# DLRM top tower: embedding lookups, pairwise dot products, three-layer scoring MLP

A Trainium2 kernel in raw Bass, and a series of changes to it. Each change is traced through the code, then its result is given.

The kernel scores 512 samples in four tiles of 128. Gathers fill `rows` for most fields, while the last seven fields are looked up by one-hot matmuls against tables split into three bf16 parts. The tensor engine turns `rows` in lots of four slots into `turned[0]` and `turned[1]`. The vector engine copies even lots, batches and chunks and the scalar engine the odd ones, while counting semaphores such as `lot_turned`, `lot_even_kept` and `lot_odd_kept` order the engines. At the checked shapes `LOTS` is 5 (`EVEN` 3, `ODD` 2), `BATCHES` is 7 and `chunk_batches` is [2, 4, 7].

## The inputs

The reference program's inputs, by name, type and shape:

~~~text
r_dense_features: float32 [512, 128]
ids: int32 [512, 26]
tbl_0: float32 [125000, 128]
tbl_1: float32 [1000, 128]
tbl_2: float32 [1250, 128]
tbl_3: float32 [1250, 128]
tbl_4: float32 [12500, 128]
tbl_5: float32 [1000, 128]
tbl_6: float32 [1250, 128]
tbl_7: float32 [12500, 128]
tbl_8: float32 [1000, 128]
tbl_9: float32 [12500, 128]
tbl_10: float32 [1250, 128]
tbl_11: float32 [12500, 128]
tbl_12: float32 [12500, 128]
tbl_13: float32 [12500, 128]
tbl_14: float32 [12500, 128]
tbl_15: float32 [12500, 128]
tbl_16: float32 [12500, 128]
tbl_17: float32 [1000, 128]
tbl_18: float32 [1000, 128]
tbl_19: float32 [1000, 128]
tbl_20: float32 [1000, 128]
tbl_21: float32 [1000, 128]
tbl_22: float32 [1000, 128]
tbl_23: float32 [1000, 128]
tbl_24: float32 [1000, 128]
tbl_25: float32 [1000, 128]
W_top1: float32 [607, 512]
b_top1: float32 [512]
W_top2: float32 [512, 256]
b_top2: float32 [256]
W_top3: float32 [256, 1]
~~~

## The kernel

This version passes the check below.

~~~python
from contextlib import ExitStack
import numpy as np
import concourse.bass as bass
from concourse import mybir
F32 = mybir.dt.float32
BF16 = mybir.dt.bfloat16
F16 = mybir.dt.float16
I32 = mybir.dt.int32
U32 = mybir.dt.uint32
ALU = mybir.AluOpType
ACT = mybir.ActivationFunctionType
P = 128
PER_BANK = 4
QUADRANT = 32
GROUPS = P // QUADRANT
def build_dlrm_tower(nc, dense, ids, tables, w_top1, b_top1, w_top2, b_top2, w_top3, out):
    B, D = dense.shape
    F = ids.shape[1]
    H1, H2 = w_top2.shape
    TILES = B // P
    PICKED = 7
    SLOTS = F + 1
    ROWS = SLOTS - PICKED
    LOTS = -(-ROWS // PER_BANK)
    QUADS = P // GROUPS
    PER_GRAM_BANK = QUADS // 2
    COLUMNS = SLOTS - 1
    PAIRS = SLOTS * (SLOTS - 1) // 2
    CHUNKS = -(-PAIRS // P)
    M1, M2 = H1 // P, H2 // P
    LAST = TILES - 1
    PAIRS0 = D
    DENSE1 = PAIRS0 + PAIRS
    VECTORS = M1 + 2 * M2
    picked = tables[F - PICKED:]
    CELLS = 8
    TABLE_P = picked[0].shape[0] // CELLS
    TABLE_BUFS = 3
    assert D == P and B == TILES * P and CHUNKS == 3 and M1 == 4 and M2 == 2 and B == 512
    assert w_top1.shape[0] == DENSE1 + D
    assert all(t.shape[0] == TABLE_P * CELLS <= 2048 for t in picked) and TABLE_P <= P
    def lot(k):
        return range(PER_BANK * k, min(PER_BANK * (k + 1), ROWS))
    pair_place = [sum(COLUMNS - k for k in range(c)) for c in range(COLUMNS)]
    chunk_rows = [min(P, PAIRS - P * c) for c in range(CHUNKS)]
    BATCHES = -(-COLUMNS // GROUPS)
    batch_columns = [range(GROUPS * k, min(GROUPS * (k + 1), COLUMNS)) for k in range(BATCHES)]
    chunk_batches = [1 + max(k for k in range(BATCHES) if pair_place[batch_columns[k][0]] < P * (c + 1))
                     for c in range(CHUNKS)]
    early = [list(range(LOTS * x // (PICKED - 1), LOTS * (x + 1) // (PICKED - 1))) for x in range(PICKED - 1)] + [[]]
    dense_v = dense.rearrange("(p t) d -> p t d", t=TILES)
    ids_v = ids.rearrange("(p t) f -> p t f", t=TILES)
    out_v = out.rearrange("(p t) o -> p (t o)", t=TILES)
    with ExitStack() as ctx:
        def sb(name, shape, dt=F32):
            return ctx.enter_context(nc.sbuf_tensor(name, shape, dt))
        def ps(name, shape):
            return ctx.enter_context(nc.psum_tensor(name, shape, F32))
        def sem(name):
            return ctx.enter_context(nc.semaphore(name))
        ident = sb("ident", [P, P])
        index = sb("index", [P, TILES, F], I32)
        rows = sb("rows", [P, TILES, ROWS, D])
        feat = sb("feat", [P, TILES, P, SLOTS + 1])
        dense_t = sb("dense_t", [P, TILES, P])
        picked_ids = sb("picked_ids", [P, TILES, PICKED])
        id_rows = sb("id_rows", [PICKED, B], F16)
        spread = sb("spread", [PICKED, PICKED, TABLE_P], F16)
        row_number = sb("row_number", [TABLE_P, CELLS])
        id_wide = sb("id_wide", [TABLE_P, 2, B], F16)
        one_hot = sb("one_hot", [TABLE_P, 2, CELLS, B], BF16)
        table = sb("table", [TABLE_P, TABLE_BUFS, CELLS * D])
        beyond = sb("beyond", [TABLE_P, CELLS * D])
        high = sb("high", [TABLE_P, 2, CELLS * D], BF16)
        mid = sb("mid", [TABLE_P, 2, CELLS * D], BF16)
        low = sb("low", [TABLE_P, 2, CELLS * D], BF16)
        gram = sb("gram", [P, COLUMNS, QUADS])
        pairs = sb("pairs", [QUADS, GROUPS, PAIRS])
        pairs_t = sb("pairs_t", [P, CHUNKS, P])
        h1 = sb("h1", [P, M1, P])
        h2 = sb("h2", [P, M2, P])
        w1_pairs = sb("w1_pairs", [P, CHUNKS, H1])
        w1_dense2 = sb("w1_dense2", [P, 2, H1])
        w1_dense = sb("w1_dense", [P, H1])
        w2 = sb("w2", [P, M1, H2])
        vectors = sb("vectors", [VECTORS, P])
        columns = sb("columns", [P, VECTORS])
        scores = sb("scores", [P, TILES])
        turned = [ps(f"turned{i}", [P, PER_BANK, P]) for i in range(2)]
        product = [ps(f"product{i}", [P, PER_GRAM_BANK, QUADRANT]) for i in range(2)]
        quad = [ps(f"quad{i}", [P, PER_BANK, GROUPS, QUADRANT]) for i in range(2)]
        late = ps("late", [P, 512])
        first = ps("first", [P, 512])
        id_wide_ps = [late, first]
        looked_up = [quad[i][:].rearrange("p a j s -> p (a j s)") for i in range(2)]
        pairs_ps = [product[0][:, 0:4, :].rearrange("p a b -> p (a b)"),
                    product[1][:, 0:4, :].rearrange("p a b -> p (a b)"), late[:, 0:P]]
        h1_ps = [[first[:, P * m:P * (m + 1)] for m in range(M1)]] * LAST + [
            [first[:, 0:P], first[:, P:2 * P], turned[1][:, 0, :], turned[1][:, 1, :]]]
        h1_starts = [(0,)] * LAST + [(0, 2)]
        h2_ps = [[late[:, P * m:P * (m + 1)] for m in range(M2)]] * LAST + [
            [late[:, 0:P], product[1][:, 0:4, :].rearrange("p a b -> p (a b)")]]
        h2_starts = [(0,)] * LAST + [(0, 1)]
        score_ps = late[:, 0:1]
        index_loaded = sem("index_loaded")
        dense_loaded = sem("dense_loaded")
        table_loaded = [sem(f"table_loaded{x}") for x in range(PICKED)]
        lot_gathered = [[sem(f"lot_gathered{t}_{k}") for k in range(LOTS)] for t in range(TILES)]
        w1_pairs_loaded = sem("w1_pairs_loaded")
        w1_dense_loaded = sem("w1_dense_loaded")
        w2_loaded = sem("w2_loaded")
        vectors_loaded = sem("vectors_loaded")
        ident_zeroed = sem("ident_zeroed")
        ident_ready = sem("ident_ready")
        row_number_ready = sem("row_number_ready")
        picked_ids_ready = sem("picked_ids_ready")
        id_rows_made = sem("id_rows_made")
        id_rows_kept = sem("id_rows_kept")
        spread_ready = sem("spread_ready")
        id_wide_made = sem("id_wide_made")
        id_wide_kept = sem("id_wide_kept")
        one_hot_made = sem("one_hot_made")
        high_made = sem("high_made")
        beyond_made = sem("beyond_made")
        mid_made = sem("mid_made")
        low_made = sem("low_made")
        looked_up_made = sem("looked_up_made")
        looked_up_kept = sem("looked_up_kept")
        w1_summed = sem("w1_summed")
        product_zeroed = sem("product_zeroed")
        columns_turned = sem("columns_turned")
        columns_ready = sem("columns_ready")
        lot_turned = sem("lot_turned")
        lot_even_kept = sem("lot_even_kept")
        lot_odd_kept = sem("lot_odd_kept")
        product_made = sem("product_made")
        product0_kept = sem("product0_kept")
        product1_kept = sem("product1_kept")
        quads_turned = sem("quads_turned")
        quads_even_kept = sem("quads_even_kept")
        quads_odd_kept = sem("quads_odd_kept")
        pairs_turned = sem("pairs_turned")
        pairs_even_kept = sem("pairs_even_kept")
        pairs_odd_kept = sem("pairs_odd_kept")
        h1_made = sem("h1_made")
        h1_kept = sem("h1_kept")
        h1_top_kept = sem("h1_top_kept")
        h2_made = sem("h2_made")
        h2_kept = sem("h2_kept")
        h2_top_kept = sem("h2_top_kept")
        score_made = sem("score_made")
        score_kept = sem("score_kept")
        stored = sem("stored")
        block = ctx.enter_context(nc.Block())
        EVEN, ODD = (LOTS + 1) // 2, LOTS // 2
        EVEN_B, ODD_B = (BATCHES + 1) // 2, BATCHES // 2
        EVEN_C, ODD_C = (CHUNKS + 1) // 2, CHUNKS // 2
        def keep_lot(copy, tile, k):
            s = lot(k)
            return copy(feat[:, tile, :, s[0]:s[-1] + 1].rearrange("d b s -> d s b"),
                        turned[k % 2][:, 0:len(s), :])
        def keep_product(copy, k):
            q = slice(PER_GRAM_BANK * k, PER_GRAM_BANK * (k + 1))
            return copy(gram[:, :, q].rearrange("p c q -> p q c"), product[k][:, :, 0:COLUMNS])
        def keep_batch(copy, k):
            for i, c in enumerate(batch_columns[k]):
                last = copy(pairs[:, :, pair_place[c]:pair_place[c] + COLUMNS - c],
                            quad[k % 2][QUADS * i:QUADS * (i + 1), k // 2, :, c + 1:SLOTS])
            return last
        def load_table(eng, x):
            eng.dma_start(table[:, x % TABLE_BUFS, :],
                          picked[x].rearrange("(p c) d -> p (c d)", c=CELLS)).then_inc(table_loaded[x], 16)
        @block.sync
        def _(sp):
            sp.dma_start(index[:], ids_v).then_inc(index_loaded, 16)
            load_table(sp, 1)
            load_table(sp, 2)
            sp.dma_start(rows[:, :, 0, :], dense_v).then_inc(dense_loaded, 16)
            at = 0
            for v, m in [(b_top1, M1), (b_top2, M2), (w_top3, M2)]:
                flat = v.rearrange("n o -> (n o)") if len(v.shape) == 2 else v
                sp.dma_start(vectors[at:at + m, :],
                             flat.rearrange("(m p) -> m p", m=m)).then_inc(vectors_loaded, 16)
                at += m
            for x in range(TABLE_BUFS, PICKED):
                sp.wait_ge(beyond_made, x - TABLE_BUFS + 1)
                load_table(sp, x)
            for c, row in enumerate([0, DENSE1]):
                sp.dma_start(w1_dense2[:, c, :], w_top1[row:row + D, :]).then_inc(w1_dense_loaded, 16)
            sp.dma_start(w2[:], w_top2.rearrange("(c p) n -> p c n", p=P)).then_inc(w2_loaded, 16)
            for c, n in enumerate(chunk_rows):
                row = PAIRS0 + P * c
                sp.dma_start(w1_pairs[0:n, c, :], w_top1[row:row + n, :]).then_inc(w1_pairs_loaded, 16)
            sp.wait_ge(score_kept, TILES)
            sp.dma_start(out_v, scores[:]).then_inc(stored, 16)
            sp.wait_ge(stored, 16)
        @block.gpsimd
        def _(pool):
            pool.wait_ge(ident_zeroed, 1)
            nc.gpsimd.affine_select(out=ident[:], in_=ident[:], compare_op=ALU.not_equal, fill=1.0, base=0,
                                    pattern=[[-1, P]], channel_multiplier=1).then_inc(ident_ready, 1)
            nc.gpsimd.iota(row_number[:], pattern=[[1, CELLS]], base=0, channel_multiplier=CELLS,
                           allow_small_or_imprecise_dtypes=True).then_inc(row_number_ready, 1)
            pool.wait_ge(index_loaded, 16)
            for tile in range(TILES):
                for s in range(1, ROWS):
                    nc.gpsimd.indirect_dma_start(
                        out=rows[:, tile, s, :], out_offset=None, in_=tables[s - 1],
                        in_offset=bass.IndirectOffsetOnAxis(ap=index[:, tile, s - 1:s].bitcast(U32), axis=0),
                    ).then_inc(lot_gathered[tile][s // PER_BANK], 16)
        @block.tensor
        def _(pe):
            pe.wait_ge(ident_ready, 1)
            pe.wait_ge(picked_ids_ready, 1)
            for tile in range(TILES):
                mm = pe.transpose(late[0:PICKED, P * tile:P * (tile + 1)], picked_ids[:, tile, :], ident[:])
            mm.then_inc(id_rows_made, 1)
            def widen(x):
                if x >= 2:
                    pe.wait_ge(id_wide_kept, x - 1)
                pe.matmul(id_wide_ps[x % 2][0:TABLE_P, :], spread[:, x, :], id_rows[:],
                          start=True, stop=True).then_inc(id_wide_made, 1)
            def look_up(x):
                if x >= 2:
                    pe.wait_ge(looked_up_kept, x - 1)
                for n, (part, made) in enumerate([(high, high_made), (mid, mid_made), (low, low_made)]):
                    pe.wait_ge(made, x + 1)
                    for c in range(CELLS):
                        if n == 0:
                            pe.wait_ge(one_hot_made, CELLS * x + c + 1)
                        mm = pe.matmul(looked_up[x % 2], part[:, x % 2, D * c:D * (c + 1)],
                                       one_hot[:, x % 2, c, :], start=(n == 0 and c == 0),
                                       stop=(n == 2 and c == CELLS - 1))
                mm.then_inc(looked_up_made, 1)
            def turn_lot(tile, k):
                if tile == 0 and k == 0:
                    pe.wait_ge(dense_loaded, 16)
                pe.wait_ge(lot_gathered[tile][k], 16 * len([s for s in lot(k) if s > 0]))
                if k % 2:
                    pe.wait_ge(lot_odd_kept, ODD * tile + k // 2)
                else:
                    pe.wait_ge(lot_even_kept, EVEN * tile + k // 2)
                for s in lot(k):
                    mm = pe.transpose(turned[k % 2][:, s % PER_BANK, :], rows[:, tile, s, :], ident[:])
                mm.then_inc(lot_turned, 1)
            def multiply(tile, bank):
                if bank == 0:
                    pe.wait_ge(lot_even_kept, EVEN * (tile + 1))
                    pe.wait_ge(lot_odd_kept, ODD * (tile + 1))
                if tile == 0:
                    pe.wait_ge(looked_up_kept, PICKED)
                    pe.wait_ge(product_zeroed, 1)
                for q in range(PER_GRAM_BANK):
                    for j in range(GROUPS):
                        f = feat[:, tile, QUADS * j + PER_GRAM_BANK * bank + q, 0:SLOTS]
                        mm = pe.matmul(product[bank][QUADRANT * j:QUADRANT * j + SLOTS, q, 0:SLOTS], f, f,
                                       start=True, stop=True)
                mm.then_inc(product_made, 1)
            def turn_batches(tile, parity):
                if parity:
                    pe.wait_ge(quads_odd_kept, ODD_B * tile)
                else:
                    pe.wait_ge(product0_kept, tile + 1)
                    pe.wait_ge(product1_kept, tile + 1)
                    pe.wait_ge(quads_even_kept, EVEN_B * tile)
                for k in range(parity, BATCHES, 2):
                    cols = batch_columns[k]
                    mm = pe.transpose(quad[parity][0:QUADS * len(cols), k // 2, :, :]
                                      .rearrange("p j s -> p (j s)"),
                                      gram[:, cols[0]:cols[-1] + 1, :].rearrange("p c q -> p (c q)"), ident[:])
                mm.then_inc(quads_turned, 1)
            def turn_pairs(tile, c):
                n, rows_ = chunk_batches[c], chunk_rows[c]
                pe.wait_ge(quads_even_kept, EVEN_B * tile + (n + 1) // 2)
                pe.wait_ge(quads_odd_kept, ODD_B * tile + n // 2)
                if c == 2:
                    if tile:
                        pe.wait_ge(score_kept, tile)
                    else:
                        pe.wait_ge(columns_ready, 1)
                for j in range(GROUPS):
                    mm = pe.transpose(pairs_ps[c][0:rows_, QUADS * j:QUADS * (j + 1)],
                                      pairs[:, j, P * c:P * c + rows_], ident[0:QUADS, 0:QUADS])
                mm.then_inc(pairs_turned, 1)
            def layer1_dense(tile, blocks=range(M1)):
                if tile:
                    pe.wait_ge(h1_kept, M1 * tile)
                else:
                    pe.wait_ge(w1_summed, 1)
                for m in blocks:
                    pe.matmul(h1_ps[tile][m], w1_dense[:, P * m:P * (m + 1)], dense_t[:, tile, :],
                              start=(m in h1_starts[tile]), stop=False, skip_group_check=True)
            def layer1_pairs(tile, c):
                if tile == 0 and c == 0:
                    pe.wait_ge(w1_pairs_loaded, 16 * CHUNKS)
                if c % 2:
                    pe.wait_ge(pairs_odd_kept, ODD_C * tile + c // 2 + 1)
                else:
                    pe.wait_ge(pairs_even_kept, EVEN_C * tile + c // 2 + 1)
                rows_ = chunk_rows[c]
                for m in range(M1):
                    mm = pe.matmul(h1_ps[tile][m], w1_pairs[0:rows_, c, P * m:P * (m + 1)], pairs_t[0:rows_, c, :],
                                   start=False, stop=(c == CHUNKS - 1), skip_group_check=True)
                    if c == CHUNKS - 1 and (m == M1 - 1 or m + 1 in h1_starts[tile]):
                        mm.then_inc(h1_made, 1)
            def layer2(tile):
                if tile == 0:
                    pe.wait_ge(w2_loaded, 16)
                for c in range(M1):
                    if tile == LAST and c >= 2:
                        pe.wait_ge(h1_top_kept, c - 1)
                    else:
                        pe.wait_ge(h1_kept, M1 * tile + c + 1)
                    for m in range(M2):
                        mm = pe.matmul(h2_ps[tile][m], w2[:, c, P * m:P * (m + 1)], h1[:, c, :],
                                       start=(c == 0 and m in h2_starts[tile]), stop=(c == M1 - 1),
                                       skip_group_check=True)
                mm.then_inc(h2_made, 1)
            def layer3(tile):
                pe.wait_ge(h2_kept, tile + 1)
                if tile == LAST:
                    pe.wait_ge(h2_top_kept, 1)
                for c in range(M2):
                    mm = pe.matmul(score_ps, h2[:, c, :], columns[:, M1 + M2 + c:M1 + M2 + c + 1],
                                   start=(c == 0), stop=(c == M2 - 1))
                mm.then_inc(score_made, 1)
            pe.wait_ge(spread_ready, 1)
            pe.wait_ge(id_rows_kept, 1)
            widen(0)
            for x in range(PICKED):
                if x + 1 < PICKED:
                    widen(x + 1)
                look_up(x)
                for k in early[x]:
                    turn_lot(0, k)
            pe.wait_ge(id_wide_kept, PICKED)
            pe.wait_ge(vectors_loaded, 48)
            pe.transpose(late[:, 0:VECTORS], vectors[:], ident[0:VECTORS, 0:VECTORS]).then_inc(columns_turned, 1)
            for tile in range(LAST):
                multiply(tile, 0)
                if tile:
                    layer3(tile - 1)
                multiply(tile, 1)
                turn_lot(tile + 1, 0)
                turn_lot(tile + 1, 1)
                turn_batches(tile, 0)
                turn_batches(tile, 1)
                layer1_dense(tile)
                turn_pairs(tile, 0)
                turn_lot(tile + 1, 2)
                turn_pairs(tile, 1)
                layer1_pairs(tile, 0)
                turn_pairs(tile, 2)
                layer1_pairs(tile, 1)
                layer1_pairs(tile, 2)
                for k in range(3, LOTS):
                    turn_lot(tile + 1, k)
                layer2(tile)
            multiply(LAST, 0)
            layer3(LAST - 1)
            layer1_dense(LAST, range(0, 2))
            multiply(LAST, 1)
            turn_batches(LAST, 0)
            turn_batches(LAST, 1)
            layer1_dense(LAST, range(2, M1))
            turn_pairs(LAST, 0)
            turn_pairs(LAST, 1)
            layer1_pairs(LAST, 0)
            turn_pairs(LAST, 2)
            layer1_pairs(LAST, 1)
            layer1_pairs(LAST, 2)
            layer2(LAST)
            layer3(LAST)
        @block.vector
        def _(dve):
            nc.vector.memset(ident[:], 0.0).then_inc(ident_zeroed, 1)
            dve.wait_ge(index_loaded, 16)
            nc.vector.tensor_copy(picked_ids[:], index[:, :, F - PICKED:F]).then_inc(picked_ids_ready, 1)
            dve.wait_ge(ident_ready, 1)
            nc.vector.tensor_copy(spread[:], ident[0:PICKED, 0:PICKED].unsqueeze(2)
                                  .to_broadcast([PICKED, PICKED, TABLE_P])).then_inc(spread_ready, 1)
            dve.wait_ge(id_rows_made, 1)
            nc.vector.tensor_copy(id_rows[:], late[0:PICKED, :]).then_inc(id_rows_kept, 1)
            dve.wait_ge(row_number_ready, 1)
            def keep_even_lot(tile, k):
                dve.wait_ge(lot_turned, LOTS * tile + k + 1)
                if k == 0:
                    nc.vector.tensor_copy(dense_t[:, tile, :], turned[0][:, 0, :])
                keep_lot(nc.vector.tensor_copy, tile, k).then_inc(lot_even_kept, 1)
            for x in range(PICKED):
                dve.wait_ge(high_made, x + 1)
                if x:
                    dve.wait_ge(low_made, x)
                nc.vector.tensor_tensor(beyond[:], table[:, x % TABLE_BUFS, :], high[:, x % 2, :],
                                        ALU.subtract).then_inc(beyond_made, 1)
                dve.wait_ge(id_wide_kept, x + 1)
                if x >= 2:
                    dve.wait_ge(looked_up_made, x - 1)
                for c in range(CELLS):
                    nc.vector.tensor_scalar(one_hot[:, x % 2, c, :], id_wide[:, x % 2, :], row_number[:, c:c + 1],
                                            None, ALU.is_equal).then_inc(one_hot_made, 1)
                dve.wait_ge(mid_made, x + 1)
                nc.vector.tensor_tensor(low[:, x % 2, :], beyond[:], mid[:, x % 2, :],
                                        ALU.subtract).then_inc(low_made, 1)
                if x:
                    for k in early[x - 1]:
                        if k % 2 == 0:
                            keep_even_lot(0, k)
            nc.vector.memset(product[0][:], 0.0)
            nc.vector.memset(product[1][:], 0.0).then_inc(product_zeroed, 1)
            for k in early[PICKED - 1]:
                if k % 2 == 0:
                    keep_even_lot(0, k)
            dve.wait_ge(w1_dense_loaded, 32)
            nc.vector.tensor_tensor(w1_dense[:], w1_dense2[:, 0, :], w1_dense2[:, 1, :],
                                    ALU.add).then_inc(w1_summed, 1)
            dve.wait_ge(columns_turned, 1)
            nc.vector.tensor_copy(columns[:], late[:, 0:VECTORS]).then_inc(columns_ready, 1)
            def keep_even_batch(tile, k):
                dve.wait_ge(quads_turned, 2 * tile + 1)
                if tile and k == 0:
                    dve.wait_ge(pairs_turned, CHUNKS * tile)
                keep_batch(nc.vector.tensor_copy, k).then_inc(quads_even_kept, 1)
            def keep_even_pairs(tile, c):
                dve.wait_ge(pairs_turned, CHUNKS * tile + c + 1)
                if tile and c == 0:
                    dve.wait_ge(h1_made, tile)
                nc.vector.tensor_copy(pairs_t[0:chunk_rows[c], c, :],
                                      pairs_ps[c][0:chunk_rows[c], :]).then_inc(pairs_even_kept, 1)
            def keep_score(tile):
                dve.wait_ge(score_made, tile + 1)
                nc.vector.tensor_copy(scores[:, tile:tile + 1], score_ps).then_inc(score_kept, 1)
            for tile in range(TILES):
                dve.wait_ge(product_made, 2 * tile + 1)
                if tile:
                    dve.wait_ge(quads_turned, 2 * tile)
                keep_product(nc.vector.tensor_copy, 0).then_inc(product0_kept, 1)
                if tile:
                    keep_score(tile - 1)
                if tile < LAST:
                    keep_even_lot(tile + 1, 0)
                keep_even_batch(tile, 0)
                keep_even_batch(tile, 2)
                keep_even_pairs(tile, 0)
                keep_even_batch(tile, 4)
                keep_even_batch(tile, 6)
                if tile < LAST:
                    keep_even_lot(tile + 1, 2)
                keep_even_pairs(tile, 2)
                if tile < LAST:
                    for k in range(4, LOTS, 2):
                        keep_even_lot(tile + 1, k)
            dve.wait_ge(h1_made, LAST + 2)
            dve.wait_ge(h2_made, LAST)
            for m in range(2, M1):
                nc.vector.tensor_scalar(h1[:, m, :], h1_ps[LAST][m], columns[:, m:m + 1], 0.0,
                                        ALU.add, ALU.max).then_inc(h1_top_kept, 1)
            dve.wait_ge(h2_made, LAST + 1)
            dve.wait_ge(score_made, LAST)
            nc.vector.tensor_scalar(h2[:, 1, :], h2_ps[LAST][1], columns[:, M1 + 1:M1 + 2], 0.0,
                                    ALU.add, ALU.max).then_inc(h2_top_kept, 1)
            keep_score(LAST)
        @block.scalar
        def _(act):
            load_table(act, 0)
            def keep_looked_up(x):
                act.wait_ge(looked_up_made, x + 1)
                nc.scalar.copy(feat[:, :, :, ROWS + x].rearrange("d t b -> d (t b)"),
                               looked_up[x % 2]).then_inc(looked_up_kept, 1)
            def keep_odd_lot(tile, k):
                act.wait_ge(lot_turned, LOTS * tile + k + 1)
                keep_lot(nc.scalar.copy, tile, k).then_inc(lot_odd_kept, 1)
            for x in range(PICKED):
                act.wait_ge(table_loaded[x], 16)
                if x >= 2:
                    act.wait_ge(looked_up_made, x - 1)
                nc.scalar.copy(high[:, x % 2, :], table[:, x % TABLE_BUFS, :]).then_inc(high_made, 1)
                act.wait_ge(id_wide_made, x + 1)
                if x >= 2:
                    act.wait_ge(one_hot_made, CELLS * (x - 1))
                nc.scalar.copy(id_wide[:, x % 2, :], id_wide_ps[x % 2][0:TABLE_P, :]).then_inc(id_wide_kept, 1)
                act.wait_ge(beyond_made, x + 1)
                nc.scalar.copy(mid[:, x % 2, :], beyond[:]).then_inc(mid_made, 1)
                if x:
                    keep_looked_up(x - 1)
                    for k in early[x - 1]:
                        if k % 2:
                            keep_odd_lot(0, k)
            keep_looked_up(PICKED - 1)
            for k in early[PICKED - 1]:
                if k % 2:
                    keep_odd_lot(0, k)
            for tile in range(TILES):
                act.wait_ge(product_made, 2 * tile + 2)
                if tile:
                    act.wait_ge(quads_turned, 2 * tile)
                keep_product(nc.scalar.copy, 1).then_inc(product1_kept, 1)
                if tile < LAST:
                    keep_odd_lot(tile + 1, 1)
                act.wait_ge(quads_turned, 2 * tile + 2)
                if tile:
                    act.wait_ge(pairs_turned, CHUNKS * tile)
                for k in range(1, BATCHES, 2):
                    keep_batch(nc.scalar.copy, k).then_inc(quads_odd_kept, 1)
                act.wait_ge(pairs_turned, CHUNKS * tile + 2)
                if tile:
                    act.wait_ge(h1_made, tile)
                nc.scalar.copy(pairs_t[:, 1, :], pairs_ps[1]).then_inc(pairs_odd_kept, 1)
                act.wait_ge(h1_made, tile + 1)
                if tile == 0:
                    act.wait_ge(columns_ready, 1)
                else:
                    act.wait_ge(h2_made, tile)
                for m in range(M1 if tile < LAST else 2):
                    nc.scalar.activation(h1[:, m, :], h1_ps[tile][m], ACT.Relu,
                                         bias=columns[:, m:m + 1]).then_inc(h1_kept, 1)
                if tile < LAST:
                    for k in range(3, LOTS, 2):
                        keep_odd_lot(tile + 1, k)
                act.wait_ge(h2_made, tile + 1)
                if tile:
                    act.wait_ge(score_made, tile)
                for m in range(M2 if tile < LAST else 1):
                    last = nc.scalar.activation(h2[:, m, :], h2_ps[tile][m], ACT.Relu,
                                                bias=columns[:, M1 + m:M1 + m + 1])
                last.then_inc(h2_kept, 1)
def kernel(**inputs):
    import concourse.bacc as bacc
    from concourse.bass_utils import run_bass_kernel_spmd
    nc = bacc.Bacc("TRN2", target_bir_lowering=False, num_devices=1)
    arrays, aps = {}, {}
    for name, value in inputs.items():
        a = np.ascontiguousarray(value)
        arrays[f"in_{name}"] = a
        aps[name] = nc.dram_tensor(f"in_{name}", a.shape, mybir.dt.from_np(a.dtype), kind="ExternalInput").ap()
    batch, fields = inputs["ids"].shape
    out = nc.dram_tensor("scores_out", (batch, 1), F32, kind="ExternalOutput").ap()
    build_dlrm_tower(nc, aps["r_dense_features"], aps["ids"], [aps[f"tbl_{f}"] for f in range(fields)],
                     aps["W_top1"], aps["b_top1"], aps["W_top2"], aps["b_top2"], aps["W_top3"], out)
    r = run_bass_kernel_spmd(nc, [arrays], core_ids=[0])
    return r.results[0]["scores_out"]
~~~

## The check

Each version is built for the chip and then run in the instruction-level simulator with its race detector on. The run must end, and the outputs must be finite and agree with the reference within bounds. A version can fail by a data race (a PSUM bank conflict among them), a semaphore race, a deadlock, NaN or inf, wrong values, a read of memory that it has not written, or a refusal by the build. The simulator fills memory that was never written with NaN and refuses most reads of bytes that still belong to an earlier tile.

## Change 1, to the kernel above

~~~diff
--- before.py
+++ after.py
@@ -358,11 +358,10 @@
                 layer2(tile)
             multiply(LAST, 0)
             layer3(LAST - 1)
-            layer1_dense(LAST, range(0, 2))
             multiply(LAST, 1)
+            layer1_dense(LAST)
             turn_batches(LAST, 0)
             turn_batches(LAST, 1)
-            layer1_dense(LAST, range(2, M1))
             turn_pairs(LAST, 0)
             turn_pairs(LAST, 1)
             layer1_pairs(LAST, 0)
~~~

The change replaces the two partial `layer1_dense` calls for the last tile with one call over all `M1` blocks, placed between `multiply(LAST, 1)` and `turn_batches(LAST, 0)`. Two things are to be checked: whether `first` and `turned[1]` have both been emptied by their readers when the call writes them, and whether the `h1_starts[LAST]` flags open each bank's accumulation before any other block adds there.

`h1_ps[LAST]` puts blocks 0 and 1 in `first` and blocks 2 and 3 in `turned[1]`. `first` was last read by the previous tile's four `Relu` activations; three tiles of four make `h1_kept` 12, the `M1 * tile` that `layer1_dense(LAST)` awaits. `turned[1]` was last read by `keep_odd_lot(LAST, 3)`, the eighth increment of `lot_odd_kept`, and `multiply(LAST, 0)`, earlier on the queue, awaits 2 * 4 = 8. Both banks are empty when the call writes them.

`h1_starts[LAST]` is (0, 2) and the loop issues blocks 0, 1, 2, 3. Block 0 opens `first` and block 2 opens `turned[1]`. The Trainium skill's page "PSUM — Partial Sum Buffer" states that such a matmul clears the written bits of its whole bank over the quadrants it writes, here all four. Blocks 1 and 3 therefore overwrite their own columns instead of adding to old data. Until `layer1_pairs(LAST, 0)` the tensor engine writes only `quad` and `product`, and `layer1_dense` makes no increment that another engine awaits.

Verdict: it passes the check.

Result: the version passed the check.

## Change 2, to the kernel above

~~~diff
--- before.py
+++ after.py
@@ -47,7 +47,8 @@
     batch_columns = [range(GROUPS * k, min(GROUPS * (k + 1), COLUMNS)) for k in range(BATCHES)]
     chunk_batches = [1 + max(k for k in range(BATCHES) if pair_place[batch_columns[k][0]] < P * (c + 1))
                      for c in range(CHUNKS)]
-    early = [list(range(LOTS * x // (PICKED - 1), LOTS * (x + 1) // (PICKED - 1))) for x in range(PICKED - 1)] + [[]]
+    EARLY = [LOTS * (x + 1) // PICKED - LOTS * x // PICKED for x in range(PICKED)]
+    early = [[k for k in range(sum(EARLY[:x]), sum(EARLY[:x + 1]))] for x in range(PICKED)]
     dense_v = dense.rearrange("(p t) d -> p t d", t=TILES)
     ids_v = ids.rearrange("(p t) f -> p t f", t=TILES)
     out_v = out.rearrange("(p t) o -> p (t o)", t=TILES)
~~~

The change computes `early` from a new list `EARLY`, spreading the first tile's lots over all `PICKED` lookup steps instead of the first `PICKED - 1`. Two things are to be checked: whether `early` still lists each lot exactly once and in ascending order, and whether a lot assigned to the final step can be turned and kept by all three engines without a circular wait before `multiply(0, 0)`.

`LOTS * x // PICKED` for x from 0 to 7 is 0, 0, 1, 2, 2, 3, 4, 5, so `EARLY` is [0, 1, 1, 0, 1, 1, 1] and sums to 5. The ranges between its partial sums adjoin, which makes `early` [[], [0], [1], [], [2], [3], [4]]. Each lot appears once and in ascending order, so `lot_turned` at k + 1 still means that lot k has been turned.

Lot 4 falls to step 6. `turn_lot(0, 4)` follows `look_up(6)` and awaits `lot_even_kept` 2: lots 0 and 2, copied in the vector engine's steps 2 and 5 after tensor steps 1 and 4. Lot 3, turned in step 5, awaits lot 1's copy, made in the scalar engine's step 3, and is itself copied in scalar step 6. After its loop the vector engine zeroes `product` and then copies lot 4 once `lot_turned` is 5; the scalar engine skips that even lot. The counts reach 3 and 2, which `multiply(0, 0)` awaits, and each wait is met by an earlier step.

Verdict: it passes the check.

Result: the version passed the check.

## Change 3, to the kernel above

~~~diff
--- before.py
+++ after.py
@@ -204,10 +204,11 @@
             pool.wait_ge(index_loaded, 16)
             for tile in range(TILES):
                 for s in range(1, ROWS):
-                    nc.gpsimd.indirect_dma_start(
-                        out=rows[:, tile, s, :], out_offset=None, in_=tables[s - 1],
-                        in_offset=bass.IndirectOffsetOnAxis(ap=index[:, tile, s - 1:s].bitcast(U32), axis=0),
-                    ).then_inc(lot_gathered[tile][s // PER_BANK], 16)
+                    for h in range(2):
+                        nc.gpsimd.indirect_dma_start(
+                            out=rows[64*h:64*h+64, tile, s, :], out_offset=None, in_=tables[s - 1],
+                            in_offset=bass.IndirectOffsetOnAxis(ap=index[0:64, tile, s - 1:s].bitcast(U32), axis=0),
+                        ).then_inc(lot_gathered[tile][s // PER_BANK], 16)
         @block.tensor
         def _(pe):
             pe.wait_ge(ident_ready, 1)
~~~

The change splits each gather into two 64-partition gathers, both taking their offsets from `index[0:64, ...]` and both incrementing the same `lot_gathered` semaphore by 16. Two things are to be checked: whether the wait on `lot_gathered` in `turn_lot` covers the completion of every gather of the lot, and whether each partition of `rows` receives the table row that its own entry in `index` names.

Each slot now issues two gathers and each adds 16 to `lot_gathered[tile][s // PER_BANK]`. Lot 0 has gathered slots 1, 2 and 3, so six gathers bring its semaphore to 96. The line in `turn_lot` is unchanged: `16 * len([s for s in lot(k) if s > 0])` is 48, half of that total. The count 48 can be reached by both halves of slot 1 and the first half of slot 2, or by increments of the other three gathers. The Trainium skill's page "DMA: Bandwidth & Descriptors" says that engines finish independently and that in-flight DMAs sharing a semaphore can fill each other's count. The wait in `turn_lot(0, 0)` therefore does not say which gathers have landed, and the transposes may read slots still in flight. This is a semaphore race, on a chip too.

Both halves take offsets from `index[0:64, ...]`, so partition 64 + i receives the row that `index` names for partition i. That second fault would show only in the finished scores; the ambiguous wait comes first.

Verdict: it fails with a semaphore race.

Result: the version failed with a semaphore race.

~~~text
SemaphoreRace: PE (I-626) waits for semaphore $109 lot_gathered0_0 >= 48, which can be met by Pool (I-86) (incremented it to 16), Pool (I-89) (incremented it to 32), Pool (I-92) (incremented it to 48) and also by Pool (I-95) (incremented it to 64), Pool (I-98) (incremented it to 80), Pool (I-101) (incremented it to 96): on hardware the wait may pass after either.
~~~

## Change 4, to the kernel above

~~~diff
--- before.py
+++ after.py
@@ -204,10 +204,11 @@
             pool.wait_ge(index_loaded, 16)
             for tile in range(TILES):
                 for s in range(1, ROWS):
-                    nc.gpsimd.indirect_dma_start(
-                        out=rows[:, tile, s, :], out_offset=None, in_=tables[s - 1],
-                        in_offset=bass.IndirectOffsetOnAxis(ap=index[:, tile, s - 1:s].bitcast(U32), axis=0),
-                    ).then_inc(lot_gathered[tile][s // PER_BANK], 16)
+                    for h in range(2):
+                        nc.gpsimd.indirect_dma_start(
+                            out=rows[64*h:64*h+64, tile, s, :], out_offset=None, in_=tables[s - 1],
+                            in_offset=bass.IndirectOffsetOnAxis(ap=index[0:64, tile, s - 1:s].bitcast(U32), axis=0),
+                        ).then_inc(lot_gathered[tile][s // PER_BANK], 16)
         @block.tensor
         def _(pe):
             pe.wait_ge(ident_ready, 1)
@@ -235,7 +236,7 @@
             def turn_lot(tile, k):
                 if tile == 0 and k == 0:
                     pe.wait_ge(dense_loaded, 16)
-                pe.wait_ge(lot_gathered[tile][k], 16 * len([s for s in lot(k) if s > 0]))
+                pe.wait_ge(lot_gathered[tile][k], 32 * len([s for s in lot(k) if s > 0]))
                 if k % 2:
                     pe.wait_ge(lot_odd_kept, ODD * tile + k // 2)
                 else:
@@ -360,9 +361,9 @@
             layer3(LAST - 1)
             layer1_dense(LAST, range(0, 2))
             multiply(LAST, 1)
+            layer1_dense(LAST, range(2, M1))
             turn_batches(LAST, 0)
             turn_batches(LAST, 1)
-            layer1_dense(LAST, range(2, M1))
             turn_pairs(LAST, 0)
             turn_pairs(LAST, 1)
             layer1_pairs(LAST, 0)
~~~

The change splits each gather into two 64-partition gathers using `index[0:64, ...]`, doubles the `lot_gathered` threshold, and moves `layer1_dense(LAST, range(2, M1))` ahead of `turn_batches(LAST, 0)`. Two things are to be checked: whether both halves of `rows` receive the table rows named by their own partitions of `index`, and whether `turned[1]` has been copied out before the moved matmuls write it.

Both passes of `for h in range(2)` take their offsets from `index[0:64, tile, s - 1:s]`, while the second writes `rows[64:128, tile, s, :]`. Partition 64 + i therefore receives the table row that `index` names for partition i. `ids_v` places sample 4p + t at partition p of tile t, so samples 256 to 511 get the gathered fields of samples 0 to 255. Their dense row and their seven picked fields remain their own, because `dense_v` and `picked_ids` cover all 128 partitions. The wait is complete: lot 0 has six gathers of 16 and awaits 32 * 3 = 96. The data is written, finite and ordered, yet the dot products of half the samples use foreign embeddings.

`layer1_dense(LAST, range(2, M1))` writes `turned[1]`, last read by `keep_odd_lot(LAST, 3)`. That copy gives the eighth `lot_odd_kept`, and `multiply(LAST, 0)`, earlier on the queue, awaits `ODD * (tile + 1)` = 8, so the move is safe. The run ends, with wrong scores for the upper half of the batch.

Verdict: it gives wrong values.

Result: the version gave wrong values.

~~~text
output 0 (512, 1): relative error 2.236e-01 (under 2e-2 is asked for); farthest at (311, 0): 0.330624520778656 for 0.12270589172840118
~~~
